# A change to a kernel

A Trainium2 kernel in raw Bass. Each change is traced through the code before it is run; then its result is given, and at the end why.

## The inputs

From the reference program:

~~~python
kernel_name = 'mk_metaformer_d2_conv_nchw256_r2_0f2673'
~~~

The reference program's inputs, by name, type and shape:

~~~text
x: float32 [2, 128, 48, 48]
L0_conv_qkv_w: float32 [384]
L0_conv_qkv_b: float32 [384]
L0_conv_out_w: float32 [128, 128]
L0_conv_pos_table: float32 [225, 8]
L0_ffn_router_w: float32 [8, 128]
L0_ffn_w1: float32 [8, 128, 128]
L0_ffn_b1: float32 [8, 128]
L0_ffn_w2: float32 [8, 128, 128]
L0_ffn_b2: float32 [8, 128]
L1_conv_W1: float32 [1, 1, 9, 1, 1]
L1_conv_W2: float32 [32, 1, 9, 9]
L1_conv_conv1_w: float32 [32, 128]
L1_conv_conv1_b: float32 [32]
L1_conv_conv2_w: float32 [128, 32]
L1_conv_conv2_b: float32 [128]
L1_conv_gn1_g: float32 [32]
L1_conv_gn1_b: float32 [32]
L1_conv_gnm_g: float32 [32]
L1_conv_gnm_b: float32 [32]
L1_conv_gn2_g: float32 [128]
L1_conv_gn2_b: float32 [128]
L1_ffn_gate_w: float32 [128, 16]
L1_ffn_gate_b: float32 [16]
L1_ffn_w1: float32 [16, 128, 256]
L1_ffn_w2: float32 [16, 128, 256]
L1_ffn_w3: float32 [16, 256, 128]
~~~

## The kernel

This version passes the check below. Parts that the changes do not touch are left out, as marked.

~~~python
import concourse.bass as bass
from concourse import mybir
from contextlib import ExitStack
def metaformer_program(nc, x_tok, params, consts, pos_bias, out_wT, conv1_wT, conv2_wT, w2_rows, w1_conv,
                       router_wT, gate_wT, gate_b, moe0_w1, moe0_w2, moe0_b1, moe0_b2, moe1_w12, moe1_w3, out):
    fp32 = mybir.dt.float32
    i32 = mybir.dt.int32
    ALU = mybir.AluOpType
    ACT = mybir.ActivationFunctionType
    AX = mybir.AxisListType.X
    ds = bass.ds
    P = 128
    NB = 2
    IMG = 48
    NT = IMG * IMG
    TT = NT // P
    HEADS, HD, WS, WK = 8, 16, 4, 8
    NW = IMG // WS
    HW_ = NW // 2
    STEPS = 2 * NW
    Q = WS * WS
    KEYS = WK * WK
    PADI = IMG + WK - WS
    TG = 3
    NG = TT // TG
    EX = (8, 16)
    RING = 4
    TILES = tuple(-(-((2 * NT + (P - 1) * e) // P) // RING) * RING for e in EX)
    EMAX = max(EX)
    JMAX = max(TILES)
    C4 = 32
    CB, CX = NW + 2, IMG + 8
# ... lines 33 to 36 left out
    with ctx:
        def sb(name, shape, dt=fp32):
            return ctx.enter_context(nc.sbuf_tensor(name, shape, dt))
        def S(name):
            if name not in names:
                names[name] = ctx.enter_context(nc.semaphore(name))
            return names[name]
        banks = [ctx.enter_context(nc.psum_tensor(f"bank{i}", [P, 512], fp32)) for i in range(8)]
        xs_dram = [[nc.dram_tensor(f"sorted_x{l}{b}", (TILES[l] * P, P), fp32).ap() for b in range(NB)] for l in range(2)]
        ys_dram = [[nc.dram_tensor(f"sorted_y{l}{b}", (TILES[l] * P, P), fp32).ap() for b in range(NB)] for l in range(2)]
        XT = [sb(f"residual{b}", [P, TT, P]) for b in range(NB)]
        TN = [sb(f"normed{b}", [P, TT, P]) for b in range(NB)]
        QY = [sb(f"qy{b}", [P, NT]) for b in range(NB)]
        CM = sb("chan_major", [P, NT])
        XPAD = [None] * NB
        KPAD = [None] * NB
        big = sb("padded_or_w12", [P, 4 * PADI * PADI])
        for b in range(NB):
            XPAD[b] = big[:, (2 * b) * PADI * PADI:(2 * b + 1) * PADI * PADI].rearrange("p (y x) -> p y x", x=PADI)
            KPAD[b] = big[:, (2 * b + 1) * PADI * PADI:(2 * b + 2) * PADI * PADI].rearrange("p (y x) -> p y x", x=PADI)
        W12 = big[:, 0:EX[1] * 512].rearrange("p (e h) -> p e h", h=512)
        W3 = sb("w3", [P, EX[1], 2, P])
        W1E = sb("moe0_w1", [P, EX[0], P])
        W2E = sb("moe0_w2", [P, EX[0], P])
        B1E = sb("moe0_b1", [P, EX[0], P])
        B2E = sb("moe0_b2", [P, EX[0], P])
        gath = sb("gathered_or_att", [P, 2 * TT * P])
        G = [gath[:, k * TT * P:(k + 1) * TT * P].rearrange("p (t c) -> p t c", c=P) for k in range(2)]
        W = HW_ * KEYS
# ... lines 66 to 81 stand in the diff
        BIAS = sb("pos_bias", [P, KEYS])
        OWT = sb("out_w", [P, P])
        OWP = sb("out_w_parity", [P, 2, P])
        C1W = sb("conv1_w", [P, C4])
        C2W = sb("conv2_w", [P, P])
# ... lines 87 to 89 left out
        RW = [sb("router_w", [P, EX[0]]), sb("gate_w", [P, EX[1]])]
        GB = sb("gate_b", [P, EX[1]])
        MXS = sb("score_max", [P, 2, HW_])
        RSM = sb("prob_sum", [P, 2, HW_])
        RRC = sb("prob_rsum", [P, 2, HW_])
        STT = sb("ln_stats", [P, TT, 6])
        LNV = sb("ln_values", [P, 6, TT])
# ... lines 97 to 104 stand in the diff
        def carve(n, width):
            nonlocal o
# ... lines 107 to 113 stand in the diff
        GST = sb("gn_stats", [P, 6, 6])
        GV = sb("gn_values", [P, 12])
        block = ctx.enter_context(nc.Block())
        order = ([("LNA", b) for b in range(NB)] + [("ATT", b) for b in range(NB)] +
                 [("R", 0, b) for b in range(NB)] + [("M", 0, b) for b in range(NB)] +
                 [p for b in range(NB) for p in (("X", b), ("R", 1, b))] +
                 [("M", 1, b) for b in range(NB)] + [("F", b) for b in range(NB)])
# ... lines 121 to 125 left out
        def t_wait_full(eng, n):
            eng.wait_ge(S("t_full"), n + 1)
        lns = [ph for ph in order if ph[0] in ("LNA", "R", "X")]
        def pe_group(pe, n, srcs, ident=IDN):
            if n >= 2:
                pe.wait_ge(S("t_free"), n - 1)
            for k, a in enumerate(srcs):
                ins = nc.tensor.transpose(banks[n % 2][:, k * P:(k + 1) * P], a, ident)
# ... lines 134 to 143 stand in the diff
                    lna(ph[1])
                elif ph[0] == "ATT":
                    att(ph[1])
                elif ph[0] == "R":
                    route(ph[1], ph[2])
                elif ph[0] == "M":
                    moe(ph[1], ph[2])
                elif ph[0] == "X":
# ... lines 152 to 157 stand in the diff
                sp.dma_start(XT[b][:, :, :], x_tok[b]).then_inc(S(f"x_in{b}"), 16)
                if b == 0:
                    sp.dma_start(CON[:, :], consts).then_inc(S("consts_in"), 16)
                    sp.dma_start(PRM[:, :], params).then_inc(S("consts_in"), 16)
                    sp.dma_start(BIAS[:, :], pos_bias).then_inc(S("consts_in"), 16)
                    sp.dma_start(OWT[:, :], out_wT).then_inc(S("consts_in"), 16)
            for dst, src in ((C1W, conv1_wT), (C2W, conv2_wT), (W1C, w1_conv), (RW[0], router_wT), (RW[1], gate_wT), (GB, gate_b)):
                sp.dma_start(dst[:, :], src).then_inc(S("small_in"), 16)
            sp.dma_start(W2R[:, :, :], w2_rows).then_inc(S("small_in"), 16)
            sp.dma_start(W1E[:, :, :], moe0_w1).then_inc(S("moe0_in"), 16)
            sp.dma_start(W2E[:, :, :], moe0_w2).then_inc(S("moe0_in"), 16)
            sp.dma_start(B1E[:, :, :], moe0_b1).then_inc(S("moe0_in"), 16)
            sp.dma_start(B2E[:, :, :], moe0_b2).then_inc(S("moe0_in"), 16)
            sp.dma_start(W3[:, :, :, :], moe1_w3).then_inc(S("moe1_in"), 16)
            sp.wait_ge(S("zeros_set"), 1)
            for l in range(2):
                for b in range(NB):
                    v = xs_dram[l][b].rearrange("(n r p) c -> n p r c", p=P, r=RING)
                    for n in range(TILES[l] // RING):
# ... lines 177 to 199 stand in the diff
            sp.dma_start(W12, moe1_w12).then_inc(S("moe1_in"), 16)
            moe(0, 0)
            moe(0, 1)
            moe(1, 0)
            moe(1, 1)
            for b in range(NB):
                for g in range(NG):
                    sp.wait_ge(S("out_ready"), b * NG + g + 1)
                    sp.dma_start(out[b, :, g * TG:(g + 1) * TG, :], XT[b][:, g * TG:(g + 1) * TG, :]).then_inc(S("out_stored"), 16)
            sp.wait_ge(S("out_stored"), 16 * NB * NG)
        @block.gpsimd
        def _(pool):
# ... lines 212 to 214 left out
            for b in range(NB):
                def step(s, hf, wy, last):
                    g = s + b * STEPS
                    if last >= 1:
                        if not isinstance(s, int) or g >= 2:
                            pool.wait_ge(S("scores"), g - 1)
                        out_ = QBD[hf].rearrange("p w (h q) -> p w h q", q=Q)
                        q_ = QY[b][:, :].rearrange("p (n q) -> p n q", q=Q)[:, ds(wy * NW + hf * HW_, HW_), :]
                        nc.gpsimd.tensor_tensor(out_, q_.unsqueeze(2).broadcast_to([P, HW_, HEADS, Q]),
                                                HM.unsqueeze(1).unsqueeze(3).broadcast_to([P, HW_, HEADS, Q]),
                                                ALU.mult).then_inc(S("qbd"), 1)
                def norm(s, hf):
                    g = s + b * STEPS
                    pool.wait_ge(S("rsum"), g + 1)
                    if not isinstance(s, int) or g >= 2:
                        pool.wait_ge(S("p_transposed"), g - 1)
                    pn = PN_[hf].rearrange("p (w k) -> p w k", k=KEYS)
                    pe_ = PE_[hf].rearrange("p (w k) -> p w k", k=KEYS)
                    nc.gpsimd.tensor_tensor(pn, pe_, RRC[:, hf, :].unsqueeze(2).broadcast_to([P, HW_, KEYS]), ALU.mult).then_inc(S("probs"), 1)
# ... lines 234 to 245 stand in the diff
                pool.wait_ge(S(f"sorted_zero{l}{b}"), 16 * (TILES[l] // RING))
                for t in range(TT):
                    for k in range(2):
                        nc.gpsimd.indirect_dma_start(xs_dram[l][b], bass.IndirectOffsetOnAxis(ap=POS[b][:, k, t:t + 1], axis=0),
# ... lines 250 to 257 stand in the diff
                    pool.wait_ge(S("combined"), n)
                for t in range(TT):
                    for k in range(2):
                        nc.gpsimd.indirect_dma_start(G[k][:, t, :], None, ys_dram[l][b],
                                                     bass.IndirectOffsetOnAxis(ap=POS[b][:, k, t:t + 1], axis=0)
# ... lines 263 to 272 left out
        def _(pe):
# ... lines 274 to 277 left out
            def att(b):
                if b == 0:
                    pe.wait_ge(S("t_free"), NB * NG)
                pe.wait_ge(S("k_ready"), b + 1)
                def scores(s, hf, wy):
                    g = s + b * STEPS
                    pe.wait_ge(S("qbd"), g + 1)
                    if not isinstance(s, int) or g >= 2:
                        pe.wait_ge(S("biased"), g - 1)
                    for w in range(HW_):
                        wx = hf * HW_ + w
                        ins = nc.tensor.matmul(banks[2 + hf][:, w * KEYS:(w + 1) * KEYS], QBD[hf][:, w, :],
                                               KPAD[b][:, ds(wy * WS, WK), wx * WS:wx * WS + WK], start=True, stop=True)
                    ins.then_inc(S("scores"), 1)
                def transposes(s, hf):
                    g = s + b * STEPS
                    pe.wait_ge(S("probs"), g + 1)
                    if not isinstance(s, int) or g >= 1:
# ... lines 296 to 329 left out
                def step(s, hf, wy, isint):
                    if not isint or s >= 3 and s - 3 < STEPS:
                        transposes(s - 3, 1 - hf)
                    if not isint or s < STEPS:
                        scores(s, hf, wy)
                    if not isint or s >= 3 and s - 3 < STEPS:
                        weigh(s - 3, 1 - hf)
                    if not isint or s >= 4 and s - 4 < STEPS:
                        project(s - 4, hf)
                for s in range(4):
                    step(s, s % 2, s // 2, True)
                with pe.Fori(2, NW) as i:
                    step(2 * i, 0, i, False)
                    step(2 * i + 1, 1, i, False)
                for s in range(STEPS, STEPS + 4):
                    step(s, s % 2, s // 2, True)
            def route(l, b):
                if l == 0:
                    for g in range(NG):
                        if g == 0:
                            pe.wait_ge(S("attn_y"), NB * STEPS)
                            pe.wait_ge(S("o_out"), NB * STEPS)
                            pe.wait_ge(S("vt_out"), NB * STEPS)
# ... lines 353 to 356 left out
                E = EX[l]
# ... lines 358 to 360 left out
                for t in range(TT):
                    ins = nc.tensor.matmul(banks[2][:, t * E:(t + 1) * E], CM[:, t * P:(t + 1) * P], RW[l][:, :], start=True, stop=True)
                ins.then_inc(S("logits"), 1)
                n = l * NB + b
                pe.wait_ge(S("chosen"), n + 1)
                nc.tensor.matmul(banks[6][:, 0:TT * E], TRI, RT[:, 5, 0:TT * E], start=True, stop=True)
                nc.tensor.matmul(banks[7][:, 0:TT * E], ONE, RT[:, 5, 0:TT * E], start=True, stop=True).then_inc(S("prefix"), 1)
            def moe(l, b):
                J = TILES[l]
                if b == 0:
                    pe.wait_ge(S("moe0_in" if l == 0 else "moe1_in"), 64 if l == 0 else 32)
# ... lines 372 to 384 stand in the diff
                    w = W12 if l else W1E
                    nc.tensor.matmul(banks[2 + r % 2][:, 0:(512 if l else P)], XTS[r % 2][:, :],
                                     w[:, ds(e, 1), :], start=True, stop=True).then_inc(S(f"h_full{l}"), 1)
                def th(j, r):
                    pe.wait_ge(S(f"hid{l}"), j + 1 + b * J)
                    if not isinstance(j, int) or b or j >= 2:
                        pe.wait_ge(S(f"ht_out{l}"), j - 1 + b * J)
# ... lines 392 to 401 stand in the diff
                    for a in range(IN // P):
                        rhs = W3[:, ds(e, 1), a, :] if l else W2E[:, ds(e, 1), :]
# ... lines 404 to 427 stand in the diff
                    pe.wait_ge(S("xt_out0"), NB * TILES[0])
                for g in range(NG):
                    pe_group(pe, group_base[("c", "X", b)] + g, [TN[b][:, g * TG + k, :] for k in range(TG)])
                pe.wait_ge(S("t_free"), group_base[("c", "X", b)] + NG)
                if b == 0:
                    pe.wait_ge(S("h_free0"), NB * TILES[0])
                    pe.wait_ge(S("ht_out0"), NB * TILES[0])
                    pe.wait_ge(S("y_ready0"), NB * TILES[0])
                xin = QY[b][:, :].rearrange("p (n y x) -> p n y x", y=WS, x=WS)
                for hh in range(2):
                    for r in range(4):
                        ins = nc.tensor.matmul(banks[2 + hh][32 * r:32 * r + 32, 0:HALF], C1W[:, :],
                                               xin[:, hh * NW * NW // 2:(hh + 1) * NW * NW // 2, r, :], start=True, stop=True)
# ... lines 441 to 448 left out
                for hh in range(2):
                    for n in range(KA * KX):
                        a, kx = divmod(n, KX)
                        ins = nc.tensor.matmul(banks[4 + hh][:, 0:HALF], TOEP[:, n, :],
                                               HP[:, hh * NW // 2 + a:hh * NW // 2 + a + NW // 2, kx:kx + IMG],
# ... lines 454 to 457 left out
                for n in range(8):
# ... lines 459 to 461 left out
                    elif n == 0 and b:
# ... lines 463 to 473 left out
        def _(act):
# ... lines 475 to 477 left out
            def evac(tag, ph, dst, sem="t_free"):
                for g in range(NG):
                    n = group_base[(tag,) + ph] + g
                    t_wait_full(act, n)
                    nc.scalar.activation(dst[:, g * TG * P:(g + 1) * TG * P], banks[n % 2][:, 0:TG * P], ACT.Copy).then_inc(S(sem), 1)
# ... lines 483 to 498 left out
            def att(b):
# ... lines 500 to 512 left out
                def outs(s, hf):
# ... lines 514 to 517 left out
                    nc.scalar.activation(PTS[hf], banks[5][:, 0:W], ACT.Copy).then_inc(S("pt_out"), 1)
                    act.wait_ge(S("v_transposed"), g + 1)
                    nc.scalar.activation(VTS[hf], banks[0][:, 0:W], ACT.Copy).then_inc(S("vt_out"), 1)
                def step(s, hf, wy, isint):
                    if not isint or s >= 3 and s - 3 < STEPS:
                        outs(s - 3, 1 - hf)
                    if not isint or 1 <= s <= STEPS:
                        expo(s - 1, 1 - hf)
                    if not isint or 2 <= s < STEPS + 2:
                        value(s - 2, hf, wy - 1)
                for s in range(4):
                    step(s, s % 2, s // 2, True)
                with act.Fori(2, NW) as i:
                    step(2 * i, 0, i, False)
                    step(2 * i + 1, 1, i, False)
                for s in range(STEPS, STEPS + 4):
                    step(s, s % 2, s // 2, True)
            def route(l, b):
                ph = ("R", l, b)
                sqrt_of(ph)
                if l == 1 or b == 1:
                    act.wait_ge(S("logits"), l * NB + b)
# ... lines 540 to 542 left out
                n = l * NB + b
                act.wait_ge(S("logit_shift"), n + 1)
                nc.scalar.activation(RT[:, 1, 0:TT * EX[l]], RT[:, 0, 0:TT * EX[l]], ACT.Exp).then_inc(S("logit_exp"), 1)
            def moe(l, b):
                J = TILES[l]
                def xt(j, r):
                    act.wait_ge(S(f"x_transposed{l}"), j + 1 + b * J)
                    if not isinstance(j, int) or b or j >= 2:
                        act.wait_ge(S(f"h_full{l}"), j - 1 + b * J)
                    nc.scalar.activation(XTS[r % 2][:, :], banks[r % 2][:, 0:P], ACT.Copy).then_inc(S(f"xt_out{l}"), 1)
                def nonlin(j, r):
                    if l:
                        act.wait_ge(S("h_full1"), j + 1 + b * J)
                        if not isinstance(j, int) or b or j >= 2:
                            act.wait_ge(S("hid1"), j - 1 + b * J)
                        nc.scalar.activation(SG[r % 2][:, :], banks[2 + r % 2][:, 0:256], ACT.Silu).then_inc(S("silu"), 1)
                    else:
                        act.wait_ge(S("h_free0"), j + 1 + b * J)
# ... lines 561 to 578 stand in the diff
                    if not l and ok(3):
# ... lines 580 to 595 stand in the diff
                def gn_sqrt(n):
                    act.wait_ge(S("gn_var"), n + 1)
                    nc.scalar.activation(GV[:, 6:7], GV[:, 5:6], ACT.Sqrt).then_inc(S("gn_std"), 1)
                act.wait_ge(S("conv1"), b + 1)
                for hh in range(2):
# ... lines 601 to 604 left out
                for hh in range(2):
                    ins = nc.scalar.activation(HP[:, 1 + hh * NW // 2:1 + (hh + 1) * NW // 2, 4:4 + IMG], HC[:, hh, :].rearrange("p (a x) -> p a x", x=IMG),
# ... lines 607 to 614 left out
                for n in range(8):
                    r, hh = divmod(n, 2)
                    act.wait_ge(S("up"), b * 8 + n + 1)
                    nc.scalar.activation(cm[:, hh * NW * NW // 2:(hh + 1) * NW * NW // 2, r, :],
# ... lines 619 to 626 left out
        def _(dve):
            chain = [0]
            def link(ins):
                chain[0] += 1
                ins.then_inc(S("dve_chain"), 1)
                dve.wait_ge(S("dve_chain"), chain[0])
            tt, ts = nc.vector.tensor_tensor, nc.vector.tensor_scalar
            def layer_norm(ph, b, eps):
# ... lines 635 to 644 left out
                ts(LNV[:, 3, :], LNV[:, 3, :], 1.0 / P, eps, ALU.mult, ALU.add).then_inc(S("ln_var"), 1)
# ... lines 646 to 650 left out
            def lna(b):
                dve.wait_ge(S(f"x_in{b}"), 16)
                if b == 0:
                    dve.wait_ge(S("consts_in"), 64)
                    ts(QS[:, 0:1], QW, HD ** -0.5, None, ALU.mult)
                    ts(QS[:, 1:2], QB, HD ** -0.5, None, ALU.mult).then_inc(S("q_scaled"), 1)
# ... lines 657 to 675 left out
                nc.vector.tensor_copy(XPAD[b][:, IMG:PADI, :], XPAD[b][:, IMG - 1:IMG, :].broadcast_to([P, PADI - IMG, PADI])).then_inc(S("edge"), 1)
            def att(b):
                def three(ap):
                    return ap.rearrange("p (w k) -> p w k", k=KEYS)
                def top(s, hf):
# ... lines 681 to 684 left out
                    tt(three(SB_[hf]), three(banks[2 + hf][:, 0:W]), BIAS[:, :].unsqueeze(1).broadcast_to([P, HW_, KEYS]), ALU.add).then_inc(S("biased"), 1)
                    dve.wait_ge(S("biased"), g + 1)
                    nc.vector.tensor_reduce(MXS[:, hf, :], three(SB_[hf]), AX, ALU.max).then_inc(S("maxed"), 1)
                    dve.wait_ge(S("maxed"), g + 1)
                    tt(three(SB_[hf]), three(SB_[hf]), MXS[:, hf, :].unsqueeze(2).broadcast_to([P, HW_, KEYS]), ALU.subtract).then_inc(S("shifted"), 1)
                def sums(s, hf):
                    g = s + b * STEPS
                    dve.wait_ge(S("exps"), g + 1)
                    nc.vector.tensor_reduce(RSM[:, hf, :], three(PE_[hf]), AX, ALU.add).then_inc(S("summed"), 1)
# ... lines 694 to 711 left out
                def step(s, hf, wy, isint):
                    if not isint or s < STEPS:
                        top(s, hf)
                    if not isint or s >= 5 and s - 5 < STEPS:
                        y_out(s - 5, 1 - hf, wy - 3 + hf)
                    if not isint or 1 <= s <= STEPS:
                        sums(s - 1, 1 - hf)
                    if not isint or s >= 3 and s - 3 < STEPS:
                        o_out(s - 3, 1 - hf)
# ... lines 721 to 727 left out
            def route(l, b):
                E, ph, n, J = EX[l], ("R", l, b), l * NB + b, TILES[l]
                c = TT * E
                if l == 0:
                    for g in range(NG):
# ... lines 733 to 735 left out
                        tt(xt, xt, banks[m % 2][:, 0:TG * P].rearrange("p (t c) -> p t c", c=P), ALU.add).then_inc(S("t_free"), 1)
# ... lines 737 to 749 left out
                tt(row(0), row(0), over_e(v[0]), ALU.subtract).then_inc(S("logit_shift"), 1)
                dve.wait_ge(S("logit_exp"), n + 1)
                link(nc.vector.tensor_reduce(v[0], row(1), AX, ALU.add))
                link(nc.vector.reciprocal(v[1], v[0]))
                link(tt(row(1), row(1), over_e(v[1]), ALU.mult))
                for k in range(2):
                    link(nc.vector.tensor_reduce(v[k], row(1), AX, ALU.max))
                    link(tt(row(0), row(1), over_e(v[k]), ALU.is_equal))
                    link(tt(row(0), row(0), over_t(REV[:, 0:E]), ALU.mult))
                    link(nc.vector.tensor_reduce(v[2], row(0), AX, ALU.max))
                    link(tt(row(2 + k), row(0), over_e(v[2]), ALU.is_equal))
                    if k == 0:
                        link(nc.vector.scalar_tensor_tensor(row(1), row(2), -2.0, row(1), ALU.mult, ALU.add))
                tt(row(5), row(2), row(3), ALU.add).then_inc(S("chosen"), 1)
                link(tt(v[2], v[0], v[1], ALU.add))
# ... lines 765 to 767 left out
                tt(GATE[b][:, 0, :], v[0], v[3], ALU.mult)
                tt(GATE[b][:, 1, :], v[1], v[3], ALU.mult)
                dve.wait_ge(S("prefix"), n + 1)
                tot = RT[:, 0, 0:c].rearrange("p (e t) -> p e t", t=TT)
                one = RT[:, 1, 0:c].rearrange("p (e t) -> p e t", t=TT)
                nc.vector.memset(RT[:, 1, 0:c], 1.0).then_inc(S("dve_chain"), 1)
                chain[0] += 1
                link(nc.vector.tensor_copy(tot, banks[7][:, 0:c].rearrange("p (t e) -> p e t", e=E)))
                link(nc.vector.memset(one[:, :, 0:1], 0.0))
                link(nc.vector.tensor_tensor_scan(RT[:, 4, 0:c], RT[:, 1, 0:c], RT[:, 0, 0:c], 0.0, ALU.mult, ALU.add))
                run_ = RT[:, 4, 0:c].rearrange("p (e t) -> p e t", t=TT)
                cnt, nt, st, en = (RS[:, k, 0:E] for k in range(4))
                nc.vector.tensor_copy(cnt, run_[:, :, TT - 1])
                link(tt(tot, run_, tot, ALU.subtract))
                tmp = RT[:, 1, 0:c].rearrange("p (e t) -> p e t", t=TT)
                if TT * P < NT:
                    raise ValueError
                link(tt(tmp, cnt.unsqueeze(2).broadcast_to([P, E, TT]), T128.unsqueeze(1).broadcast_to([P, E, TT]), ALU.is_gt))
                link(nc.vector.tensor_reduce(nt, tmp, AX, ALU.add))
                link(nc.vector.tensor_tensor_scan(en, ONE[:, 0:E], nt, 0.0, ALU.mult, ALU.add))
                link(tt(st, en, nt, ALU.subtract))
                ej = EJ[:, 0:E * J // 2].rearrange("p (j e) -> p j e", e=E)
                jh = J // 2
# ... lines 791 to 797 stand in the diff
                for k in range(2):
                    link(tt(row(0), row(2 + k), row(4), ALU.mult))
                    link(nc.vector.tensor_reduce(v[2], row(0), AX, ALU.add))
                    ins = nc.vector.tensor_copy(POS[b][:, k, :], v[2])
                    if k == 0:
                        link(ins)
# ... lines 804 to 849 stand in the diff
                    link(tt(XT[b][:, :, :], XT[b][:, :, :], TN[b][:, :, :], ALU.add))
                for g in range(NG):
                    dve.wait_ge(S(f"gathered{g}"), 16 * 2 * TG * (l * NB + b + 1))
                    for k in range(2):
                        for t in range(g * TG, (g + 1) * TG):
                            ins = nc.vector.scalar_tensor_tensor(XT[b][:, t, :], G[k][:, t, :], GATE[b][:, k, t:t + 1], XT[b][:, t, :], ALU.mult, ALU.add)
# ... lines 856 to 859 left out
                    elif g < NG - 1:
# ... lines 861 to 864 left out
            def conv(b):
                combine(0, b)
                layer_norm(("X", b), b, 1e-6)
                def gn(n, chunks, gamma, beta):
# ... lines 869 to 872 left out
                    ts(GV[:, 0:1], GV[:, 2:3], 1.0, None, ALU.mult)
                    link(tt(GV[:, 4:5], GV[:, 2:3], GV[:, 2:3], ALU.mult))
                    tt(GV[:, 1:2], GV[:, 4:5], GV[:, 3:4], ALU.add).then_inc(S("gn_in"), 1)
# ... lines 876 to 878 left out
                    link(tt(GV[:, 4:5], GV[:, 2:3], GV[:, 2:3], ALU.mult))
                    link(tt(GV[:, 5:6], GV[:, 3:4], GV[:, 4:5], ALU.subtract))
                    ts(GV[:, 5:6], GV[:, 5:6], 1e-5, None, ALU.add).then_inc(S("gn_var"), 1)
                    dve.wait_ge(S("gn_std"), n + 1)
                    link(nc.vector.reciprocal(GV[:, 9:10], GV[:, 6:7]))
                    link(tt(GV[:, 7:8], GV[:, 9:10], gamma, ALU.mult))
                    link(tt(GV[:, 10:11], GV[:, 2:3], GV[:, 7:8], ALU.mult))
                    tt(GV[:, 8:9], beta, GV[:, 10:11], ALU.subtract).then_inc(S("gn_coef"), 1)
# ... lines 887 to 891 left out
                link(tt(XT[b][:, :, :], XT[b][:, :, :], TN[b][:, :, :], ALU.add))
# ... lines 893 to 895 left out
                for g in range(NG):
# ... lines 897 to 899 left out
                    tt(xt, xt, banks[m % 2][:, 0:TG * P].rearrange("p (t c) -> p t c", c=P), ALU.add).then_inc(S("t_free"), 1)
                dve.wait_ge(S("t_free"), group_base[("z", "X", b)] + NG)
            run(dve, lna=lna, att=att, route=route, moe=moe, conv=conv, fin=lambda b: combine(1, b, "out_ready"))
def constants():
    import numpy as np
    P, E, J, TT = 128, 16, 52, 18
    p = np.arange(P)
    j = np.arange(7)[:, None, None] + 1
    d = ((p[None, :, None] % 32) - np.arange(32)[None, None, :] + 4 == j)
    cols = [np.eye(P), p[:, None] < p[None, :], np.ones((P, P)),
            ((p[:, None] % 32) // 2 == (p[None, :] % 32) // 2) / 8.0, (p[:, None] // 8 == p[None, :] // 8) / 8.0,
# ... lines 911 to 917 stand in the diff
    import concourse.bacc as _bacc
    from concourse import mybir as _mybir
    from concourse.bass_utils import run_bass_kernel_spmd as _run
    a = {k: np.asarray(v) for k, v in inputs.items()}
    P = 128
    x = a["x"].reshape(2, P, 12, 4, 12, 4).transpose(0, 2, 4, 3, 5, 1).reshape(2, 18, P, P).transpose(0, 2, 1, 3)
    qw, qb = a["L0_conv_qkv_w"].reshape(3, P), a["L0_conv_qkv_b"].reshape(3, P)
    rep = lambda v: np.tile(v, 4)
    params = np.stack([qw[0], qb[0], qw[1], qb[1], qw[2], qb[2], rep(a["L1_conv_conv1_b"]), rep(a["L1_conv_gn1_g"]), rep(a["L1_conv_gn1_b"]),
                       rep(a["L1_conv_gnm_g"]), rep(a["L1_conv_gnm_b"]), a["L1_conv_conv2_b"], a["L1_conv_gn2_g"], a["L1_conv_gn2_b"],
                       a["L1_conv_gn2_b"], a["L1_conv_gn2_b"]], axis=1)
    qi, qj, ki, kj = np.ix_(np.arange(4), np.arange(4), np.arange(8), np.arange(8))
# ... lines 930 to 932 left out
    w2_rows = np.zeros((4, 32, 12, 9), np.float32)
# ... lines 934 to 937 left out
    bc = lambda v: np.broadcast_to(v, (P,) + v.shape)
    arrays = {
        "x_tok": x, "params": params, "consts": constants(), "pos_bias": pos_bias,
        "out_wT": a["L0_conv_out_w"].T, "conv1_wT": a["L1_conv_conv1_w"].T, "conv2_wT": np.tile(a["L1_conv_conv2_w"].T, (4, 1)),
# ... lines 942 to 945 left out
        "moe1_w12": np.concatenate([a["L1_ffn_w1"], a["L1_ffn_w2"]], axis=2).transpose(1, 0, 2),
# ... lines 947 to 950 left out
    for name in arrays:
        arrays[name] = np.ascontiguousarray(arrays[name])
        args.append(nc.dram_tensor("in_" + name, arrays[name].shape, _mybir.dt.from_np(arrays[name].dtype), kind="ExternalInput").ap())
    args.append(nc.dram_tensor("out", (2, P, 18, P), _mybir.dt.float32, kind="ExternalOutput").ap())
# ... lines 955 to 958 left out
~~~

## The check

Each version is built for the chip and then run in the instruction-level simulator with its race detector on. The run must end, and the outputs must be finite and agree with the reference within bounds. A version can fail by a data race, a semaphore race, a deadlock, NaN or inf, wrong values, a read of memory that it has not written, or a refusal by the build. The simulator fills memory that was never written with NaN and refuses most reads of bytes that still belong to an earlier tile.

## Change 1, to the kernel above

~~~diff
--- before.py
+++ after.py
@@ -66,16 +66,17 @@
         QBD = [gath[:, h * HW_ * P:(h + 1) * HW_ * P].rearrange("p (w m) -> p w m", m=P) for h in range(2)]
         o = 2 * HW_ * P
         VST, SB_, PE_, PN_ = ([gath[:, o + (2 * k + h) * W:o + (2 * k + h + 1) * W] for h in range(2)] for k in range(4))
-        att2 = sb("att2_or_moe", [P, 2 * RING * P + 2 * P + 6 * 256])
+        att2 = sb("att2_or_moe", [P, 6 * W])
         VTS, PTS = ([att2[:, (2 * k + h) * W:(2 * k + h + 1) * W] for h in range(2)] for k in range(2))
         OS = [att2[:, 4 * W + h * 192:4 * W + (h + 1) * 192].rearrange("p (a w q) -> p a w q", a=2, q=Q) for h in range(2)]
         TOEP = sb("toeplitz", [P, KA * KX, P])
-        CON = sb("consts", [P, 5 * P + 8 + 2 + 32 + 7 * 32 + EMAX + JMAX + TT])
+        CON = sb("consts", [P, 5 * P + 8 + 2 + 32 + 7 * 32 + EMAX + JMAX + TT + RING])
         IDN, TRI, ONE, G2, G8 = (CON[:, k * P:(k + 1) * P] for k in range(5))
         o = 5 * P
         HM, PAR, I32, DJ = CON[:, o:o + 8], CON[:, o + 8:o + 10], CON[:, o + 10:o + 42], CON[:, o + 42:o + 42 + 224]
         o += 42 + 224
         REV, JI, T128 = CON[:, o:o + EMAX], CON[:, o + EMAX:o + EMAX + JMAX], CON[:, o + EMAX + JMAX:o + EMAX + JMAX + TT]
+        POW = CON[:, o + EMAX + JMAX + TT:o + EMAX + JMAX + TT + RING]
         PRM = sb("params", [P, 16])
         (QW, QB, KW, KB, VW, VB, C1B, N1G, N1B, NMG, NMB, C2B, N2G, N2B) = (PRM[:, k:k + 1] for k in range(14))
         QS = sb("q_scaled", [P, 2])
@@ -97,8 +98,9 @@
         RT = sb("route", [P, 6, EMAX * TT])
         RS = sb("route_small", [P, 8, EMAX])
         RV = sb("route_rows", [P, 4, TT])
+        RV4 = sb("route_packed", [P, JMAX // RING])
         EJ = sb("expert_cmp", [P, EMAX * JMAX // 2])
-        EID = [[sb(f"expert_of_tile{l}{b}", [P, TILES[l]], i32) for b in range(NB)] for l in range(2)]
+        EPK = [[sb(f"experts_of_group{l}{b}", [P, TILES[l] // RING], i32) for b in range(NB)] for l in range(2)]
         POS = [sb(f"slot{b}", [P, 2, TT], i32) for b in range(NB)]
         GATE = [sb(f"gate{b}", [P, 2, TT]) for b in range(NB)]
         o = 0
@@ -107,7 +109,11 @@
             views = [att2[:, o + k * width:o + (k + 1) * width] for k in range(n)]
             o += n * width
             return views
-        XS, YS, XTS, SG, HD_, HTS = carve(RING, P), carve(RING, P), carve(2, P), carve(2, 256), carve(2, 256), carve(2, 256)
+        XTS, SG, HD_, HTS = carve(2, P), carve(2, 256), carve(2, 256), carve(2, 256)
+        o = EX[1] * 512
+        XG, YG = ([big[:, o + (2 * k + h) * RING * P:o + (2 * k + h + 1) * RING * P].rearrange("p (r c) -> p r c", c=P)
+                   for h in range(2)] for k in range(2))
+        XS, YS = ([g[h][:, r, :] for h in range(2) for r in range(RING)] for g in (XG, YG))
         ZER = sb("zeros", [P, 512])
         HC = sb("conv_mid", [P, 2, HALF])
         HP = sb("conv_padded", [P, CB, CX])
@@ -134,10 +140,11 @@
             ins.then_inc(S("t_full"), 1)
         def ln_no(ph):
             return lns.index(ph) + 1
-        def xs_value(j, r, b, J):
-            if isinstance(j, int):
-                return 16 * (j // RING + 1 + b * J // RING)
-            return (j - r) * (16 // RING) + 16 * (1 + b * J // RING)
+        def through_buffer(l, h):
+            return (TILES[l] // RING + 1 - h) // 2
+        def ys_free(eng, l, b, j, r, h):
+            if r == 0 and (not isinstance(j, int) or b or j // RING >= 2):
+                eng.wait_ge(S(f"ys_out{l}{h}"), (j - RING * h) * (16 // (2 * RING)) + 16 * b * through_buffer(l, h))
         def run(eng, lna, att, route, moe, conv, fin=None):
             for ph in order:
                 if ph[0] == "LNA":
@@ -152,6 +159,34 @@
                     conv(ph[1])
                 elif fin:
                     fin(ph[1])
+        def tile_groups(eng, l, b, step, lag, experts=True):
+            J, E = TILES[l], EX[l]
+            words = EPK[l][b]
+            held = eng.alloc_register(name=f"word_before_{eng.engine.name}{l}{b}") if experts else None
+            top = 16 ** RING - 1
+            def group(q, h, first=False, last=False):
+                prev = eng.snap(held, min_val=0, max_val=top) if experts and not first else None
+                now = []
+                def load():
+                    if experts and not last and not now:
+                        now.append(eng.value_load(words[0:1, ds(q, 1)], min_val=0, max_val=top))
+                for r in range(RING if not last else lag):
+                    def expert(k):
+                        word, slot = (now[0], r - k) if k <= r else (prev, RING + r - k)
+                        return (word >> (4 * slot)) & (E - 1) if slot else word & (E - 1)
+                    step(q * RING + r, r, h, expert, load)
+                if experts and not last:
+                    eng.reg_mov(held, now[0])
+            n = J // RING
+            turns = (n - 2) // 2
+            group(0, 0, first=True)
+            group(1, 1)
+            with eng.Fori(1, turns + 1) as turn:
+                for h in range(2):
+                    group(turn * 2 + h, h)
+            for q in range(2 * turns + 2, n):
+                group(q, q % 2)
+            group(n, n % 2, last=True)
         @block.sync
         def _(sp):
             for b in range(NB):
@@ -177,23 +212,30 @@
                         sp.dma_start(v[n], ZER[:, :].rearrange("p (r c) -> p r c", c=P)).then_inc(S(f"sorted_zero{l}{b}"), 16)
             def moe(l, b):
                 J = TILES[l]
-                def load(j, r):
-                    if not isinstance(j, int) or j >= RING or b:
-                        sp.wait_ge(S(f"x_transposed{l}"), j - RING + 1 + b * J)
-                    sp.dma_start(XS[r][:, :], xs_dram[l][b].rearrange("(j p) c -> p j c", p=P)[:, ds(j, 1), :]).then_inc(S(f"xs_in{l}{r}"), 16)
-                def store(j, r):
-                    sp.wait_ge(S(f"y_ready{l}"), j + 1 + b * J)
-                    sp.dma_start(ys_dram[l][b].rearrange("(j p) c -> p j c", p=P)[:, ds(j, 1), :], YS[r][:, :]).then_inc(S(f"ys_out{l}{r}"), 16)
+                n = J // RING
+                xs = xs_dram[l][b].rearrange("(q r p) c -> q p r c", p=P, r=RING)
+                ys = ys_dram[l][b].rearrange("(q r p) c -> q p r c", p=P, r=RING)
+                def load(q, h):
+                    if not isinstance(q, int) or q >= 2:
+                        sp.wait_ge(S(f"x_transposed{l}"), RING * (q - 1) + b * J)
+                    elif b:
+                        sp.wait_ge(S(f"x_transposed{l}"), b * J)
+                    sp.dma_start(XG[h], xs[ds(q, 1)].rearrange("o p r c -> p (o r) c")).then_inc(S(f"xs_in{l}{h}"), 16)
+                def store(q, h):
+                    sp.wait_ge(S(f"y_ready{l}"), RING * (q + 1) + b * J)
+                    sp.dma_start(ys[ds(q, 1)].rearrange("o p r c -> p (o r) c"), YG[h]).then_inc(S(f"ys_out{l}{h}"), 16)
                 sp.wait_ge(S(f"scattered{l}{b}"), 16 * 2 * TT)
-                for j in range(RING):
-                    load(j, j)
-                with sp.Fori(0, J // RING - 1) as turn:
-                    i = turn * RING
-                    for r in range(RING):
-                        load(i + (RING + r), r)
-                        store(i + r, r)
-                for r in range(RING):
-                    store(J - RING + r, r)
+                for q in range(2):
+                    load(q, q)
+                turns = (n - 2) // 2
+                with sp.Fori(0, turns) as turn:
+                    for h in range(2):
+                        load(turn * 2 + (2 + h), h)
+                        store(turn * 2 + h, h)
+                for q in range(2 * turns, n):
+                    if q + 2 < n:
+                        load(q + 2, q % 2)
+                    store(q, q % 2)
             sp.wait_ge(S("attn_y"), NB * STEPS)
             sp.wait_ge(S("scores"), NB * STEPS)
             sp.wait_ge(S("v_staged"), NB * STEPS)
@@ -234,12 +276,16 @@
                 pool.wait_ge(S("q_ready"), NG * (b + 1))
                 step(0, 0, 0, 1)
                 step(1, 1, 0, 1)
+                step(2, 0, 1, 1)
                 norm(0, 0)
-                with pool.Fori(1, NW) as i:
+                step(3, 1, 1, 1)
+                norm(1, 1)
+                with pool.Fori(2, NW) as i:
                     step(2 * i, 0, i, 1)
+                    norm(2 * i - 2, 0)
+                    step(2 * i + 1, 1, i, 1)
                     norm(2 * i - 1, 1)
-                    step(2 * i + 1, 1, i, 1)
-                    norm(2 * i, 0)
+                norm(STEPS - 2, 0)
                 norm(STEPS - 1, 1)
             def scatter(l, b):
                 pool.wait_ge(S(f"routed{l}{b}"), 1)
@@ -250,8 +296,8 @@
                                                      TN[b][:, t, :], None).then_inc(S(f"scattered{l}{b}"), 16)
             def gather(l, b):
                 n = l * NB + b
-                for r in range(RING):
-                    pool.wait_ge(S(f"ys_out{l}{r}"), 16 * (b + 1) * TILES[l] // RING)
+                for h in range(2):
+                    pool.wait_ge(S(f"ys_out{l}{h}"), 16 * (b + 1) * through_buffer(l, h))
                 if n == 3:
                     pool.wait_ge(S("out_ready"), NG)
                 elif n:
@@ -372,13 +418,13 @@
                     pe.wait_ge(S("t_free"), max(v for k, v in group_base.items() if k[1:3] == ("R", l)) + NG)
                 pe.wait_ge(S(f"routed{l}{b}"), 1)
                 IN = 2 * P if l else P
-                def tx(j, r):
-                    pe.wait_ge(S(f"xs_in{l}{r}"), xs_value(j, r, b, J))
+                def tx(j, r, h):
+                    if r == 0:
+                        pe.wait_ge(S(f"xs_in{l}{h}"), (j - RING * h) * (16 // (2 * RING)) + 16 * (1 + b * through_buffer(l, h)))
                     if not isinstance(j, int) or b or j >= 2:
                         pe.wait_ge(S(f"xt_out{l}"), j - 1 + b * J)
-                    nc.tensor.transpose(banks[r % 2][:, 0:P], XS[r][:, :], IDN).then_inc(S(f"x_transposed{l}"), 1)
-                def hid(j, r):
-                    e = pe.value_load(EID[l][b][0:1, ds(j, 1)], min_val=0, max_val=EX[l] - 1)
+                    nc.tensor.transpose(banks[r % 2][:, 0:P], XS[h * RING + r], IDN).then_inc(S(f"x_transposed{l}"), 1)
+                def hid(j, r, e):
                     pe.wait_ge(S(f"xt_out{l}"), j + 1 + b * J)
                     if not isinstance(j, int) or b or j >= 2:
                         pe.wait_ge(S("hid1" if l else "h_free0"), j - 1 + b * J)
@@ -392,10 +438,9 @@
                     for a in range(IN // P):
                         ins = nc.tensor.transpose(banks[4 + r % 2][:, a * P:(a + 1) * P], HD_[r % 2][:, a * P:(a + 1) * P], IDN)
                     ins.then_inc(S(f"ht_full{l}"), 1)
-                def ym(j, r):
+                def ym(j, r, e):
                     if isinstance(j, int) and j == 0 and b == 0:
                         pe.wait_ge(S(f"routed{l}1"), 1)
-                    e = pe.value_load(EID[l][b][0:1, ds(j, 1)], min_val=0, max_val=EX[l] - 1)
                     pe.wait_ge(S(f"ht_out{l}"), j + 1 + b * J)
                     if not isinstance(j, int) or b or j >= 2:
                         pe.wait_ge(S(f"y_ready{l}"), j - 1 + b * J)
@@ -404,24 +449,19 @@
                         ins = nc.tensor.matmul(banks[6 + r % 2][:, 0:P], HTS[r % 2][:, a * P:(a + 1) * P], rhs,
                                                start=(a == 0), stop=(a == IN // P - 1))
                     ins.then_inc(S(f"y_full{l}"), 1)
-                def step(j, r):
+                def step(j, r, h, expert, load):
                     ok = lambda k: not isinstance(j, int) or 0 <= j - k < J
                     if ok(0):
-                        tx(j, r)
+                        tx(j, r, h)
                     if ok(3):
                         th(j - 3, (r + 1) % RING)
                     if ok(1):
-                        hid(j - 1, (r + 3) % RING)
-                    if ok(3):
-                        ym(j - 3, (r + 1) % RING)
-                for j in range(RING):
-                    step(j, j)
-                with pe.Fori(1, J // RING) as turn:
-                    i = turn * RING
-                    for r in range(RING):
-                        step(i + r, r)
-                for j in range(J, J + 3):
-                    step(j, j % RING)
+                        hid(j - 1, (r + 3) % RING, expert(1))
+                    if r == 0:
+                        load()
+                    if ok(4):
+                        ym(j - 4, r, expert(4))
+                tile_groups(pe, l, b, step, 4)
             def conv(b):
                 pe.wait_ge(S("ln_done"), ln_no(("X", b)))
                 if b == 0:
@@ -561,18 +601,17 @@
                         if not isinstance(j, int) or b or j >= 2:
                             act.wait_ge(S("ht_full0"), j - 1 + b * J)
                         nc.scalar.activation(HD_[r % 2][:, 0:P], SG[r % 2][:, 0:P], ACT.Gelu).then_inc(S("hid0"), 1)
-                def tail(j, r):
+                def tail(j, r, h=None):
                     if l:
                         act.wait_ge(S("y_full1"), j + 1 + b * J)
-                        if not isinstance(j, int) or b or j >= RING:
-                            act.wait_ge(S(f"ys_out1{r}"), xs_value(j, r, b, J) - 16)
-                        nc.scalar.activation(YS[r][:, :], banks[6 + r % 2][:, 0:P], ACT.Copy).then_inc(S("y_ready1"), 1)
+                        ys_free(act, 1, b, j, r, h)
+                        nc.scalar.activation(YS[h * RING + r], banks[6 + r % 2][:, 0:P], ACT.Copy).then_inc(S("y_ready1"), 1)
                     else:
                         act.wait_ge(S("ht_full0"), j + 1 + b * J)
                         if not isinstance(j, int) or b or j >= 2:
                             act.wait_ge(S("y_full0"), j - 1 + b * J)
                         nc.scalar.activation(HTS[r % 2][:, 0:P], banks[4 + r % 2][:, 0:P], ACT.Copy).then_inc(S("ht_out0"), 1)
-                def step(j, r):
+                def step(j, r, h, expert, load):
                     ok = lambda k: not isinstance(j, int) or 0 <= j - k < J
                     if ok(0):
                         xt(j, r)
@@ -580,16 +619,9 @@
                         tail(j - 3, (r + 1) % RING)
                     if ok(1):
                         nonlin(j - 1, (r + 3) % RING)
-                    if l and ok(3):
-                        tail(j - 3, (r + 1) % RING)
-                for j in range(RING):
-                    step(j, j)
-                with act.Fori(1, J // RING) as turn:
-                    i = turn * RING
-                    for r in range(RING):
-                        step(i + r, r)
-                for j in range(J, J + 3):
-                    step(j, j % RING)
+                    if l and ok(4):
+                        tail(j - 4, r, 1 - h)
+                tile_groups(act, l, b, step, 4, experts=False)
             def conv(b):
                 sqrt_of(("X", b))
                 evac("c", ("X", b), QY[b])
@@ -791,7 +823,11 @@
                 for hh in range(2):
                     link(tt(ej, en.unsqueeze(1).broadcast_to([P, jh, E]), JI[:, hh * jh:(hh + 1) * jh].unsqueeze(2).broadcast_to([P, jh, E]), ALU.is_le))
                     link(nc.vector.tensor_reduce(RT[:, 1, hh * jh:(hh + 1) * jh], ej, AX, ALU.add))
-                nc.vector.tensor_scalar_min(EID[l][b][:, :], RT[:, 1, 0:J], float(E - 1))
+                link(nc.vector.tensor_scalar_min(RT[:, 1, 0:J], RT[:, 1, 0:J], float(E - 1)))
+                er = RT[:, 1, 0:J].rearrange("p (g r) -> p g r", r=RING)
+                link(tt(er, er, POW.unsqueeze(1).broadcast_to([P, J // RING, RING]), ALU.mult))
+                link(nc.vector.tensor_reduce(RV4[:, 0:J // RING], er, AX, ALU.add))
+                nc.vector.tensor_copy(EPK[l][b][:, :], RV4[:, 0:J // RING])
                 link(nc.vector.scalar_tensor_tensor(RT[:, 4, 0:c].rearrange("p (t e) -> p e t", e=E), st.unsqueeze(2).broadcast_to([P, E, TT]),
                                                     float(P), tot, ALU.mult, ALU.add))
                 link(tt(row(4), row(4), banks[6][:, 0:c].rearrange("p (t e) -> p t e", e=E), ALU.add))
@@ -804,46 +840,38 @@
                 ins.then_inc(S(f"routed{l}{b}"), 1)
             def moe(l, b):
                 J = TILES[l]
-                def first(j, r):
+                def first(j, r, e):
                     if l:
                         dve.wait_ge(S("silu"), j + 1 + b * J)
                         if not isinstance(j, int) or b or j >= 2:
                             dve.wait_ge(S("ht_full1"), j - 1 + b * J)
                         tt(HD_[r % 2][:, :], SG[r % 2][:, :], banks[2 + r % 2][:, 256:512], ALU.mult).then_inc(S("hid1"), 1)
                         return
-                    e = dve.value_load(EID[0][b][0:1, ds(j, 1)], min_val=0, max_val=EX[0] - 1)
                     dve.wait_ge(S("h_full0"), j + 1 + b * J)
                     if not isinstance(j, int) or b or j >= 2:
                         dve.wait_ge(S("hid0"), j - 1 + b * J)
                     tt(SG[r % 2][:, 0:P], banks[2 + r % 2][:, 0:P], B1E[:, ds(e, 1), :].rearrange("p a c -> p (a c)"), ALU.add).then_inc(S("h_free0"), 1)
-                def second(j, r):
+                def second(j, r, e, h=None):
                     if l:
                         dve.wait_ge(S("ht_full1"), j + 1 + b * J)
                         if not isinstance(j, int) or b or j >= 2:
                             dve.wait_ge(S("y_full1"), j - 1 + b * J)
                         nc.vector.tensor_copy(HTS[r % 2][:, :], banks[4 + r % 2][:, 0:256]).then_inc(S("ht_out1"), 1)
                         return
-                    e = dve.value_load(EID[0][b][0:1, ds(j, 1)], min_val=0, max_val=EX[0] - 1)
                     dve.wait_ge(S("y_full0"), j + 1 + b * J)
-                    if not isinstance(j, int) or b or j >= RING:
-                        dve.wait_ge(S(f"ys_out0{r}"), xs_value(j, r, b, J) - 16)
-                    tt(YS[r][:, :], banks[6 + r % 2][:, 0:P], B2E[:, ds(e, 1), :].rearrange("p a c -> p (a c)"), ALU.add).then_inc(S("y_ready0"), 1)
-                def step(j, r):
+                    ys_free(dve, 0, b, j, r, h)
+                    tt(YS[h * RING + r], banks[6 + r % 2][:, 0:P], B2E[:, ds(e, 1), :].rearrange("p a c -> p (a c)"), ALU.add).then_inc(S("y_ready0"), 1)
+                def step(j, r, h, expert, load):
                     ok = lambda k: not isinstance(j, int) or 0 <= j - k < J
                     if l and ok(3):
-                        second(j - 3, (r + 1) % RING)
+                        second(j - 3, (r + 1) % RING, None)
                     if ok(1):
-                        first(j - 1, (r + 3) % RING)
-                    if not l and ok(3):
-                        second(j - 3, (r + 1) % RING)
-                for j in range(RING):
-                    step(j, j)
-                with dve.Fori(1, J // RING) as turn:
-                    i = turn * RING
-                    for r in range(RING):
-                        step(i + r, r)
-                for j in range(J, J + 3):
-                    step(j, j % RING)
+                        first(j - 1, (r + 3) % RING, None if l else expert(1))
+                    if r == 0:
+                        load()
+                    if not l and ok(4):
+                        second(j - 4, r, expert(4), 1 - h)
+                tile_groups(dve, l, b, step, 4, experts=not l)
             def combine(l, b, done=None):
                 if l == 0:
                     dve.wait_ge(S("scattered0%d" % b), 16 * 2 * TT)
@@ -911,7 +939,7 @@
             p[:, None] // 16 == np.arange(8)[None, :], (p[:, None] // 16) % 2 == np.arange(2)[None, :],
             p[:, None] % 32 == np.arange(32)[None, :], d.transpose(1, 0, 2).reshape(P, 224),
             np.broadcast_to(E - np.arange(E), (P, E)), np.broadcast_to(np.arange(J), (P, J)),
-            np.broadcast_to(128 * np.arange(TT), (P, TT))]
+            np.broadcast_to(128 * np.arange(TT), (P, TT)), np.broadcast_to(16 ** np.arange(4), (P, 4))]
     return np.ascontiguousarray(np.concatenate([np.asarray(c, np.float32) for c in cols], axis=1))
 def kernel(**inputs):
     import numpy as np
~~~

### Trace

**Step 1. The diff in order.**
- SBUF: `att2` becomes `[P, 6 * W]`; `CON` gains RING columns, viewed as `POW`.
- Routing memory: `RV4` is new; `EPK` replaces `EID`.
- `carve` loses XS and YS; `XG`, `YG` are placed inside `big`, and `XS`, `YS` become eight views each.
- `xs_value` goes; `through_buffer`, `ys_free` and `tile_groups` come.
- SP: loads and stores move four tiles each, on semaphores `xs_in{l}{h}` and `ys_out{l}{h}`.
- Pool attention: the order of `step` and `norm` changes, and the loop starts at 2. `gather` waits on the two new semaphores.
- PE, ACT, DVE: the lag of y goes from 3 to 4; experts come from a packed word.
- DVE `route` packs the experts; `constants()` appends powers of 16.

**Step 2. Sizes.** NT=2304, TT=18, NW=12, HW_=6, W=384, STEPS=24, PADI=52. TILES: 5624//128=43, rounded to 44; 6640//128=51, rounded to 52. Groups n are 11 and 13. `att2` holds 2304 columns: OS ends at 1536+384=1920, and carve uses 256+1536=1792. `big` has 10816 columns; XG spans 8192..9216 and YG 9216..10240, so both fit, just after W12. `att2` shrinks by 2 KiB a partition and EPK is a quarter of EID, so total space falls.

**Step 3. Does XG or YG overwrite KPAD[1] (8112..10816) while attention reads it?** SP runs `sp.wait_ge(S("attn_y"), NB * STEPS)`, `scores` and `v_staged` before W12 and before `moe(0, 0)`. PE reads KPAD only in `scores`, and all 48 are waited for. YG's first write by DVE waits `y_full0`, which descends from `xs_in`, so it is behind the same waits. Closed by those three lines.

**Step 4. SP loop and XG reuse.** For n=11, turns=4: loads 0,1; loop loads 2..9 and stores 0..7; the tail does load 10, store 8, store 9, store 10. For n=13, turns=5: loop loads 2..11, stores 0..9; tail load 12 and stores 10..12. `load(q)` waits `RING * (q - 1) + b * J`; q=2 waits 4, which is group 0 transposed. For b=1, q=0,1 waits J. The rearrangement gives row 512q+128r+p, equal to tile 4q+r, and `(o r)` merges because o has stride 4·16384 and r 16384.

**Step 5. Counts.** `through_buffer` is 6 and 5 for l=0, 7 and 6 for l=1. `tx` waits `(j - 4h)*2 + 16*(1 + b*tb)`: j=8m+4h gives 16(m+1). Group 10 of b=0 gives 96, and b=1 group 0 gives 112. Could two DMAs in flight fill one semaphore, the hazard the DMA page of the Trainium skill warns of? A reload of one half waits for the transposes of that half, which waited on its full count. For stores, `ys_free` at r=0 demands all m earlier stores of that half before y is written, and the next store needs that y through `y_ready`. One in flight per semaphore. `gather` waits 16(b+1)·tb, consistent.

**Step 6. Indices of y.** At step j, `ym(j - 4, r, ...)` has tile parity r; DVE and ACT write `YS[(1-h)*RING + r]`, the half of group q-1. In the first loop turn, h=0, j=8: y tile 4, half 1, wait (4-4)*2=0; h=1, j=12: tile 8, half 0, wait 16, i.e. store 0. Last group for n=11 is (11,1): y tiles 40..43 go to half 0, as group 10 should.

**Step 7. Expert words.** r=0: `expert(1)` uses prev slot 3 before `load()`; `expert(4)` uses prev slot 0. r=1..3: `expert(1)` uses now slot r-1, `expert(4)` prev slot r. Group 0 has prev None, but `ok(1)` at j=0 and `ok(4)` for j<4 are false. In the last group j=44, `expert(1)` is prev slot 3; j=45 fails `ok(1)`, so `now[0]` is never indexed while empty. Is prev stale across the loop edge? In the loop each group with experts calls `eng.snap(held, ...)` at its start, and `reg_mov(held, now[0])` stands at its end, after prev's last use. Groups 0,1,2..9,10 (and 2..11,12) all run once.

**Step 8. Packing.** Experts are clamped to E-1, multiplied by 1,16,256,4096, and summed: at most 65535, exact in fp32, and equal to `top`. `POW` starts after T128, matching the appended column block. Each of min, multiply and reduce is inside `link`, so the same-engine read-after-write warning of the VectorE page is met. The copy into `EPK` is not linked, but linked DVE operations follow it before `routed`; PE waits `routed{l}{b}` before its first word, and DVE reads after those later completion waits.

**Step 9. Lag 4: is there a cycle?** l=0, step j: PE `tx(j)` needs xt_out of tile j-2; `th(j-3)` needs hid of j-3 (ACT step j-2); `hid(j-1)` needs xt_out j-1 and h_free j-3; `ym(j-4)` needs ht_out j-4 (ACT step j-1) and y_ready j-6 (DVE step j-2). Nothing on PE step j needs another engine's step j. ACT `tail(j-3)` needs y_full j-5, PE step j-1. l=1: DVE `second(j-3)` needs the same; ACT `tail(j-4)` needs PE step j. SP store q needs y of tile 4q+3, made in step 4q+7, before any load later than q+1 is required. `ys_free` of group q+2 is in step 4q+12, after store q can issue. No cycle. HTS and the banks keep their two-tile parity, J being even.

**Step 10. Does an l=1 write of YG meet an l=0 store?** The first two groups at b=0 do not wait in `ys_free`. ACT reaches them after both conv phases, whose combine waits `gathered`, and gather waits all `ys_out0`. Ordered.

**Step 11. Pool attention.** Norms run 0, 1, then 2..21 in the loop, then 22, 23; steps 0..23. `step(2i)` needs scores 2i-2, whose PE step first needs probs 2i-5; norms through 2i-3 have run. `norm(2i-2)` needs rsum from DVE step 2i-1, with scores 2i-1 whose query was made earlier, and p_transposed 2i-4, PE step 2i-1, needing probs 2i-4: done. Last: `norm(23)` needs PE step 24 with probs 21, done in trip i=11. For b=1, `step(2)` waits scores 25, which is PE's first step of image 1. The unprinted waits of `expo` on probs are not seen; a two-buffer rule needs only norm two back, which is done.

**Step 12. Weighing.** No order, count, index or bound has failed. Residual risk lies in builder calls not printed elsewhere (`alloc_register`, shifts and masks of loaded words), on which the Trainium skill does not say anything. The riskiest new access is the YG half rewritten while its store is in flight, closed by `eng.wait_ge(S(f"ys_out{l}{h}"), ...)` in `ys_free`. The forecast is a pass.

Verdict before the run: it passes the check (chance of passing: 80 in 100).

### Result

The version passed the check.

## Why change 1 passed

A near version failed with a semaphore race:

~~~text
SemaphoreRace: PE (I-2383) waits for semaphore $115 xs_in0 >= 16, which can be met by SP (I-124) (incremented it to 16) and also by SP (I-125) (incremented it to 32): on hardware the wait may pass after either.
~~~

From that version to this one:

~~~diff
--- before.py
+++ after.py
@@ -141,9 +141,9 @@
         def ln_no(ph):
             return lns.index(ph) + 1
-        def stores_of(l, h):
+        def through_buffer(l, h):
             return (TILES[l] // RING + 1 - h) // 2
         def ys_free(eng, l, b, j, r, h):
             if r == 0 and (not isinstance(j, int) or b or j // RING >= 2):
-                eng.wait_ge(S(f"ys_out{l}{h}"), (j - RING * h) * (16 // (2 * RING)) + 16 * b * stores_of(l, h))
+                eng.wait_ge(S(f"ys_out{l}{h}"), (j - RING * h) * (16 // (2 * RING)) + 16 * b * through_buffer(l, h))
         def run(eng, lna, att, route, moe, conv, fin=None):
             for ph in order:
@@ -221,5 +221,5 @@
                     elif b:
                         sp.wait_ge(S(f"x_transposed{l}"), b * J)
-                    sp.dma_start(XG[h], xs[ds(q, 1)].rearrange("o p r c -> p (o r) c")).then_inc(S(f"xs_in{l}"), 16)
+                    sp.dma_start(XG[h], xs[ds(q, 1)].rearrange("o p r c -> p (o r) c")).then_inc(S(f"xs_in{l}{h}"), 16)
                 def store(q, h):
                     sp.wait_ge(S(f"y_ready{l}"), RING * (q + 1) + b * J)
@@ -298,5 +298,5 @@
                 n = l * NB + b
                 for h in range(2):
-                    pool.wait_ge(S(f"ys_out{l}{h}"), 16 * (b + 1) * stores_of(l, h))
+                    pool.wait_ge(S(f"ys_out{l}{h}"), 16 * (b + 1) * through_buffer(l, h))
                 if n == 3:
                     pool.wait_ge(S("out_ready"), NG)
@@ -421,5 +421,5 @@
                 def tx(j, r, h):
                     if r == 0:
-                        pe.wait_ge(S(f"xs_in{l}"), (j + RING + b * J) * 4)
+                        pe.wait_ge(S(f"xs_in{l}{h}"), (j - RING * h) * (16 // (2 * RING)) + 16 * (1 + b * through_buffer(l, h)))
                     if not isinstance(j, int) or b or j >= 2:
                         pe.wait_ge(S(f"xt_out{l}"), j - 1 + b * J)
~~~

The easiest place to break was the completion count of the two first loads. SP issues `load(q, q)` for q = 0 and 1 back to back, with nothing between them at b = 0, so both DMAs are in flight while PE waits for the first.

The near version put both on `xs_in{l}`, with the wait `(j + RING + b * J) * 4`, which is 16 at j = 0. Its message names that pair: PE (I-2383) waits for `xs_in0 >= 16`, which SP (I-124) or SP (I-125) can meet.

This version increments `xs_in{l}{h}`, and `tx` waits on the same half: 16 for group 0, and 96 for group 10 at l = 0, b = 0. A reload of a half follows `sp.wait_ge(S(f"x_transposed{l}"), RING * (q - 1) + b * J)`, or, for the first two loads of b = 1, the wait for `b * J`, and those transposes followed the previous full count, so one load is outstanding per semaphore.

The message names the fault, and the DMA page of the Trainium skill gives the rule: one semaphore per in-flight slot, since engines of a later DMA can fill the count. The earlier kernel had it as `xs_in{l}{r}`, one per slot. The stores keep it with `ys_out{l}{h}` and `ys_free`.

The trace in hindsight. Step 5 decided it: it asked whether two DMAs in flight could fill one semaphore, which is the near version's fault, and closed that with the reload's wait. That wait suffices only because each half has its own semaphore; the near version has the same wait. Step 12 ranked the `YG` rewrite as riskiest instead, a choice of emphasis. Step 3's claim that PE reads KPAD only in `scores` and step 11's word on `expo` lean on left-out lines. The pass settles for the simulator the doubt about `alloc_register`, the shifts and the masks; a chip run is not run.

To carry over. When per-slot DMA buffers are merged into larger halves, check that each half with a load in flight keeps its own semaphore, and that its reload waits for a consumer which itself waited for the previous full count.
